# A change to a kernel

A Trainium2 kernel in raw Bass. Each change is traced through the code before it is run; then its result is given, and at the end why.

## The inputs

From the reference program:

~~~python
kernel_name = 'mk_flamingo_gated_d1_seqx_r8_5054a7'
~~~

The reference program's inputs, by name, type and shape:

~~~text
x: float32 [8, 128, 512]
ctx_4096: float32 [8, 128, 512]
mask_BxSxS2_bk0: bool [8, 128, 128]
g_xattn: float32 [1]
g_ffn: float32 [1]
L0_xattn_position_bias: float32 [32, 128, 128]
L0_xattn_ln_weight: float32 [512]
L0_xattn_w_q: float32 [4096, 512]
L0_xattn_w_k: float32 [4096, 512]
L0_xattn_w_v: float32 [4096, 512]
L0_xattn_w_out: float32 [512, 4096]
L0_ffn_router_w: float32 [512, 16]
L0_ffn_router_b: float32 [16]
L0_ffn_router_bias: float32 [16]
L0_ffn_ew1: float32 [16, 512, 128]
L0_ffn_eb1: float32 [16, 128]
L0_ffn_ew2: float32 [16, 512, 128]
L0_ffn_eb2: float32 [16, 128]
L0_ffn_ew3: float32 [16, 128, 512]
L0_ffn_eb3: float32 [16, 512]
L0_ffn_sw1: float32 [512, 256]
L0_ffn_sb1: float32 [256]
L0_ffn_sw2: float32 [512, 256]
L0_ffn_sb2: float32 [256]
L0_ffn_sw3: float32 [256, 512]
L0_ffn_sb3: float32 [512]
~~~

## The kernel

This version passes the check below. Parts that the changes do not touch are left out, as marked.

~~~python
from contextlib import ExitStack
import concourse.bass as bass
from concourse import mybir
F32 = mybir.dt.float32
F32R = mybir.dt.float32r
I32 = mybir.dt.int32
U8 = mybir.dt.uint8
ALU = mybir.AluOpType
ACT = mybir.ActivationFunctionType
AX = mybir.AxisListType
P = 128
B = 8
D = 512
C = D // P
T = B * P
H = 32
G = 4
NG = H // G
HALF = T // 2
BH = B // 2
E = 16
EG = 4
EM = E // EG
SH = 2
# ... lines 25 to 30 stand in the diff
EPS = 1e-5
BIG = 1e30
def need(eng, sem, count):
    if not isinstance(count, int) or count > 0:
        eng.wait_ge(sem, count)
def build(nc, x, ctxT, mask, gains, pbias, lnw, wqk, wv, wo, sw12, sw3, ew12, eb12, ew3, rw, rb, b3, out):
    with ExitStack() as stack:
        base = (nc.sbuf_base + 63) // 64 * 64
        top = [0]
        def place(name, shape, dtype, at=None):
            size = 1
            for n in shape[1:]:
                size *= n
            size = (size * (1 if dtype == U8 else 4) + 31) // 32 * 32
            if at is None:
                at, top[0] = top[0], top[0] + size
            return nc.alloc_sbuf_tensor_at(name, shape, dtype, offset=base + at)
        def room(size):
            at, top[0] = top[0], top[0] + size
            return at
        at_ctx_hi, at_ctx_lo = room(C * T * 4), room(C * T * 4)
# ... lines 52 to 65 left out
        acc = place("acc", [P, B, D], F32)
# ... lines 67 to 70 left out
        at_v = room(B * G * P * 4)
# ... lines 72 to 75 left out
        at_qk = room(2 * T * 4)
# ... lines 77 to 86 left out
        ident = place("ident", [P, P], F32)
        gain = place("gain", [P, 2], F32)
# ... lines 89 to 98 left out
        rms_scale = place("rms_scale", [P, B], F32)
# ... lines 100 to 106 stand in the diff
        rw_hi = place("rw_hi", [P, C, E], F32R)
# ... lines 108 to 113 left out
        x2n = place("x2n", [P, B, D], F32, at_v)
        x_res = place("x_res", [P, B, D], F32, at_wv)
        w12_hi, w12_lo, w12_raw, w3_hi, w3_lo, w3_raw = [], [], [], [], [], []
# ... lines 117 to 126 left out
        hT_hi = [place(f"hT_hi{n}", [P, T], F32R, at_attn + n * T * 4) for n in range(SH)]
        hT_lo = [place(f"hT_lo{n}", [P, T], F32R, at_attn + (SH + n) * T * 4) for n in range(SH)]
        silu = place("silu", [P, 2, HALF], F32, at_attn + 2 * SH * T * 4)
        hT = place("hT", [P, 2, HALF], F32, at_attn + (2 * SH + 1) * T * 4)
        at_b3 = at_attn + (2 * SH + 2) * T * 4
        b3_raw = place("b3_raw", [3 * GP, D], F32, at_b3)
        b3_s = place("b3_s", [3 * GP, D], F32R, at_b3 + D * 4)
        logitsT = place("logitsT", [E, T], F32, at_b3 + 2 * D * 4)
        gT = place("gT", [3 * GP, T], F32R, at_b3 + 2 * D * 4)
# ... lines 136 to 152 stand in the diff
            for n in shape[1:]:
                size *= n
            at, cursor[0] = cursor[0], cursor[0] + (size + 31) // 32 * 32
# ... lines 156 to 162 stand in the diff
        cum = small("cum", [P, B + 1, E])
        masks_before = small("masks_before", [P, 2 * B, E])
        at_sums = cursor[0]
        sums = [small(f"sums{n}", [P, 2 * B, E]) for n in range(2)]
        blocks_i = small("blocks_i", [P, E], I32)
# ... lines 168 to 179 stand in the diff
        owner = small("owner", [1, NS], I32)
        round_up_i = small("round_up_i", [1, 2], I32)
# ... lines 182 to 186 left out
        ps_job = [bank("ps_job0"), bank("ps_job1")]
        ps_score = [bank("ps_score0"), bank("ps_score1")]
        ps_turn = [bank("ps_turn0"), bank("ps_turn1")]
        ps_attn = [bank("ps_attn0"), bank("ps_attn1")]
        ps_first_v = ps_job + ps_turn + ps_score + ps_attn
# ... lines 192 to 202 stand in the diff
        ctx_in = [sem(f"ctx_in{c}") for c in range(C)]
        x_in = [sem(f"x_in{t}") for t in range(B)]
        mask_in, gain_in, lnw_in, wv_in, wo_in = map(sem, ("mask_in", "gain_in", "lnw_in", "wv_in", "wo_in"))
        wqk_in = [sem("wqk_in0"), sem("wqk_in1")]
        pos_in = [sem("pos_in0"), sem("pos_in1")]
        x_res_in, rw_in, rb_in, b3_in = map(sem, ("x_res_in", "rw_in", "rb_in", "b3_in"))
# ... lines 209 to 217 stand in the diff
        wqk_hi_done, wqk_split = sem("wqk_hi_done"), sem("wqk_split")
# ... lines 219 to 221 left out
        w3_hi_done, w3_split = sem("w3_hi_done"), sem("w3_split")
        rw_split = sem("rw_split")
        x_normed, residual_added, shift_ready, logits_copied, logitsT_psum = map(
            sem, ("x_normed", "residual_added", "shift_ready", "logits_copied", "logitsT_psum"))
        ident_done, mask_done, gain_done = sem("ident_done"), sem("mask_done"), sem("gain_done")
        rank_done, rms_ready, ln_ready = map(sem, ("rank_done", "rms_ready", "ln_ready"))
        var_ready, rstd_ready, half_done = sem("var_ready"), sem("rstd_ready"), sem("half_done")
        xn_ready, xT_psum, xT_hi_done, xT_split = map(sem, ("xn_ready", "xT_psum", "xT_hi_done", "xT_split"))
# ... lines 230 to 238 left out
        h_psum, silu_done, h_gated, h_hi_done, h_split = map(
            sem, ("h_psum", "silu_done", "h_gated", "h_hi_done", "h_split"))
        gT_psum, gT_sbuf, shared_psum, shared_added = map(
# ... lines 242 to 265 stand in the diff
                sp.dma_start(ctx_raw[:, c], ctxT[:, c]).then_inc(ctx_in[c], 16)
                sp.dma_start(wv_raw[:, c], wv[0, :, c]).then_inc(ctx_in[c], 16)
            for t in range(B):
                sp.dma_start(acc[:, t], x[t]).then_inc(x_in[t], 16)
            sp.dma_start(wqk_raw[:, 0], wqk[0]).then_inc(wqk_in[0], 16)
            def load_step(g, j, first):
# ... lines 272 to 275 left out
                need(sp, bias_ready, i - 1)
# ... lines 277 to 284 stand in the diff
            sp.dma_start(rw_raw[:], rw).then_inc(rw_in, 16)
            sp.dma_start(rb_s[:], rb.partition_broadcast(P)).then_inc(rb_in, 16)
            sp.wait_ge(const_done, 1)
# ... lines 288 to 295 left out
            for n in range(SH):
                sp.dma_start(w12_raw[n][:], sw12[n]).then_inc(w12_in[n], 16)
# ... lines 298 to 300 left out
            for n in range(0, E, E // 4):
                sp.dma_start(ew12_s[:, n:n + E // 4], ew12[n:n + E // 4].rearrange("e p c k -> p e c k"))\
# ... lines 303 to 350 stand in the diff
            nc.gpsimd.memset(ident[:], 0.0).then_inc(ident_done, 1)
# ... lines 352 to 361 stand in the diff
            pool.wait_ge(half_done, 1)
            def to_minus_half(dst, src, count):
                pool.wait_ge(var_ready, count)
# ... lines 365 to 387 left out
            nc.gpsimd.iota(rank_i[:], pattern=[[0, B], [-1, E]], base=E, channel_multiplier=0).then_inc(rank_done, 1)
            nc.gpsimd.iota(block_no_i[:], pattern=[[1, NS]], base=0, channel_multiplier=0).then_inc(rank_done, 1)
            nc.gpsimd.memset(gates[:, 0:1, :], 1.0).then_inc(rank_done, 1)
            nc.gpsimd.memset(gates3[:], 0.0).then_inc(rank_done, 1)
            nc.gpsimd.iota(round_up_i[:], pattern=[[-1, 2]], base=1, channel_multiplier=0).then_inc(rank_done, 1)
# ... lines 393 to 435 stand in the diff
                n = len(pairs)
                for k, (l_hi, l_lo, r_hi, r_lo) in enumerate(pairs):
                    nc.tensor.matmul(psum, l_lo, r_hi, start=(k == 0), stop=False)
                    nc.tensor.matmul(psum, l_hi, r_lo, start=False, stop=False)
                    last = nc.tensor.matmul(psum, l_hi, r_hi, start=False, stop=(closed and k == n - 1))
                return last
            def cols(t, w=P):
                return slice(t * w, (t + 1) * w)
# ... lines 444 to 595 left out
            def shared_h(n, which, half, chunks=range(C)):
# ... lines 597 to 603 stand in the diff
                    nc.tensor.matmul(psum[:], w_hi, xT_lo[:, c, tok], start=False, stop=False)
                    last = nc.tensor.matmul(psum[:], w_hi, xT_hi[:, c, tok], start=False, stop=(c == C - 1))
                if C - 1 in chunks:
                    last.then_inc(h_psum, 1)
# ... lines 608 to 622 left out
            def turn_logits(half):
                pe.wait_ge(logits_copied, half + 1)
                for t in range(BH * half, BH * (half + 1)):
                    last = nc.tensor.transpose(ps_turn[0][:, cols(t, E)], logitsT[:, cols(t)], ident[0:E, 0:E])
# ... lines 627 to 631 left out
            shared_h(0, 1, 1)
            pe.wait_ge(w12_split, 2)
# ... lines 634 to 641 stand in the diff
                             start=True, stop=False)
            nc.tensor.matmul(ps_score[1][:, 0:B * E], ones[:], cum[:, 0:B].rearrange("p t e -> p (t e)"),
# ... lines 644 to 649 stand in the diff
                for b in range(BH):
# ... lines 651 to 717 stand in the diff
            act.dma_start(lnw_s[:], lnw.partition_broadcast(P)).then_inc(lnw_in, 16)
            act.dma_start(mask_u8[:], mask.rearrange("b q k -> q b k")).then_inc(mask_in, 16)
            def copy(dst, src):
                return nc.scalar.activation(dst, src, ACT.Copy)
            def tokens_hi(t, n, psum):
                act.wait_ge(xT_psum, n + 1)
# ... lines 724 to 815 left out
            for half in range(2):
                act.wait_ge(logitsT_psum, half + 1)
# ... lines 818 to 852 stand in the diff
            links = [0]
            def chain(ins):
                links[0] += 1
                ins.then_inc(dve_chain, 1)
                dve.wait_ge(dve_chain, links[0])
            def split(hi, lo, raw, in_sem, in_count, hi_sem, done_sem, count):
# ... lines 859 to 999 left out
# ... lines 1000 to 1015 stand in the diff
                chain(V.tensor_reduce(ones[0][:], src[:], AX.X, ALU.max))
                chain(V.tensor_tensor(tiles[0][:], src[:], along(ones[0][:], n), ALU.is_equal))
# ... lines 1018 to 1034 left out
            V.tensor_tensor(logits[:], ps_turn[0][:, 0:B * E].rearrange("p (t e) -> p t e", t=B),
                            rb_s[:, 0].unsqueeze(1).broadcast_to([P, B, E]), ALU.add).then_inc(logits_read, 1)
# ... lines 1037 to 1046 stand in the diff
            chain(V.reciprocal(r1[2][:], r1[1][:]))
# ... lines 1048 to 1057 stand in the diff
            chain(V.tensor_tensor(kept[:].rearrange("p t (g m) -> p (t g) m", g=EG),
                                  scores[:].rearrange("p t (g m) -> p (t g) m", g=EG),
                                  rg[9][:].rearrange("p t g -> p (t g)").unsqueeze(2).broadcast_to([P, B * EG, EM]),
                                  ALU.add))
            picked = pick_two(kept, rt[9], rank[:], rt[3:9], r1[3:7], E)
# ... lines 1063 to 1073 left out
            V.tensor_copy(gates3[:, :, 0, 0:E + 1], by_tile(gates_hi)).then_inc(gates_done, 1)
# ... lines 1075 to 1082 stand in the diff
            V.tensor_copy(nblocks[:], blocks_i[:])
# ... lines 1084 to 1091 left out
            chain(V.scalar_tensor_tensor(
                out=slots[:], in0=first_slot[:].unsqueeze(1).broadcast_to([P, B, E]), scalar=float(P),
# ... lines 1094 to 1141 stand in the diff
           L0_ffn_sw1, L0_ffn_sb1, L0_ffn_sw2, L0_ffn_sb2, L0_ffn_sw3, L0_ffn_sb3):
# ... lines 1143 to 1145 left out
    def chunks(wT, width):
# ... lines 1147 to 1182 left out
    for name in arrays:
        a = arrays[name] = np.ascontiguousarray(arrays[name])
        args.append(nc.dram_tensor(f"{name}_dram", a.shape, mybir.dt.from_np(a.dtype), kind="ExternalInput").ap())
# ... lines 1186 to 1189 left out
~~~

## The check

Each version is built for the chip and then run in the instruction-level simulator with its race detector on. The run must end, and the outputs must be finite and agree with the reference within bounds. A version can fail by a data race, a semaphore race, a deadlock, NaN or inf, wrong values, a read of memory that it has not written, or a refusal by the build. The simulator fills memory that was never written with NaN and refuses most reads of bytes that still belong to an earlier tile.

## Change 1, to the kernel above

~~~diff
--- before.py
+++ after.py
@@ -25,6 +25,7 @@
 TOP = 2
 NB = (TOP * T + E * (P - 1)) // P
 NS = NB + 1
+XB = 4
 assert NS == H
 GP = 32
 W12 = 2 * C * P
@@ -100,7 +101,13 @@
         rms_shift = place("rms_shift", [P, B], F32)
         rms = place("rms", [P, B], F32)
         minus_half = place("minus_half", [P, B], F32)
-        zeros = place("zeros", [P, D], F32)
+        at_row_no = room((P + NS) * 4)
+        token_of = place("token_of", [P, NS], I32)
+        gate_of = place("gate_of", [P, NS], F32)
+        token_no = place("token_no", [P, B], F32)
+        slot_at = place("slot_at", [P, TOP * B], I32)
+        base_i = place("base_i", [P, TOP * B], I32)
+        gate_hi, gate_lo = place("gate_hi", [P, TOP * B], F32R), place("gate_lo", [P, TOP * B], F32)
         ones = place("ones", [P, P], F32)
         before = place("before", [P, P], F32)
         rw_raw = place("rw_raw", [P, C, E], F32)
@@ -136,17 +143,28 @@
         assert at_ctx_hi + E * W12 * 4 <= at_xT
         ew12_s = place("ew12_s", [P, E, C, 2 * P], F32, at_ctx_hi)
         w3_s = place("w3_s", [P, E, D], F32, at_xT)
-        cursor = [at_qk]
-        def two(name, cols):
-            at, cursor[0] = cursor[0], cursor[0] + 2 * cols * 4
-            return [place(f"{name}{n}", [P, cols], F32, at + n * cols * 4) for n in range(2)]
-        xb, xbT, y_out, bias_b, h_b = (two("xb", D), two("xbT", D), two("y_out", D), two("bias_b", 2 * P),
-                                       two("h_b", 2 * P))
-        assert cursor[0] <= at_qk + SH * (2 * W12 + 8) * 4
+        at_w12 = [at_qk + n * (2 * W12 + 8) * 4 for n in range(SH)]
+        at = at_w12[0]
+        block_hot = place("block_hot", [P, TOP * B, NS], F32, at)
+        token_part = place("token_part", [P, TOP * B, NS], F32R, at + TOP * B * NS * 4)
+        gate_part = place("gate_part", [P, TOP * B, 2, NS], F32R, at + 2 * TOP * B * NS * 4)
+        assert at + 4 * TOP * B * NS * 4 <= at_w12[0] + 2 * W12 * 4
+        row_hot = place("row_hot", [P, TOP * B, P], F32R, at_w12[1])
+        assert TOP * B * P * 4 <= 2 * W12 * 4
+        cursor = [at_w12[0]]
+        def several(name, cols, count=2):
+            at, cursor[0] = cursor[0], cursor[0] + count * cols * 4
+            return [place(f"{name}{n}", [P, cols], F32, at + n * cols * 4) for n in range(count)]
+        xbT, y_out = several("xbT", D), several("y_out", D)
+        assert cursor[0] <= at_w12[0] + 2 * W12 * 4
+        cursor = [at_w12[1]]
+        h_b, silu_b, h_gate_b, hT_b = (several("h_b", 2 * P), several("silu_b", P), several("h_gate_b", P),
+                                       several("hT_b", P))
+        assert cursor[0] <= at_w12[1] + 2 * W12 * 4
         cursor = [at_attn + 2 * SH * T * 4]
-        silu_b, h_gate_b, hT_b = two("silu_b", P), two("h_gate_b", P), two("hT_b", P)
+        xb = several("xb", D, XB)
         assert cursor[0] <= at_attn + (2 * SH + 2) * T * 4
-        y_pick = place("y_pick", [P, TOP, B, D], F32, at_ctx_hi)
+        bias_all = place("bias_all", [P, E, 2 * P], F32, at_v)
         cursor = [at_wo]
         def small(name, shape, dtype=F32):
             size = 4
@@ -156,7 +174,9 @@
             return place(name, shape, dtype, at)
         gates = small("gates", [P, 1 + E, B])
         gates3 = small("gates3", [P, B, 3, GP])
-        rt = [small(f"rt{n}", [P, B, E]) for n in range(11)]
+        rt = [small(f"rt{n}", [P, B, E]) for n in range(3)]
+        at_rt3 = cursor[0]
+        rt += [small(f"rt{n}", [P, B, E]) for n in range(3, 11)]
         rg = [small(f"rg{n}", [P, B, EG]) for n in range(10)]
         r1 = [small(f"r1_{n}", [P, B]) for n in range(7)]
         rank_i = small("rank_i", [P, B, E], I32)
@@ -168,12 +188,18 @@
         scan = [small(f"scan{n}", [P, E // 2 + E]) for n in range(2)]
         nblocks = small("nblocks", [P, E])
         first_slot = small("first_slot", [P, E])
-        slot_f = [small(f"slot_f{n}", [P, B]) for n in range(TOP)]
-        slot_i = [small(f"slot_i{n}", [P, B], I32) for n in range(TOP)]
-        gate_raw = small("gate_raw", [P, TOP, B])
-        gate_f = small("gate_f", [P, TOP, B])
+        slot_f = small("slot_f", [P, TOP * B])
+        slot_i = small("slot_i", [P, TOP * B], I32)
+        block_i, row_i = small("block_i", [P, TOP * B], I32), small("row_i", [P, TOP * B], I32)
+        block_f, row_f = small("block_f", [P, TOP * B]), small("row_f", [P, TOP * B])
+        gate_raw = small("gate_raw", [P, TOP * B])
         block_no_i = small("block_no_i", [1, NS], I32)
         block_no = small("block_no", [1, NS])
+        row_no = place("row_no", [P, P], F32, at_row_no)
+        row_no_i = place("row_no_i", [P, P], I32, at_rt3)
+        slot_no_i = place("slot_no_i", [P, NS], I32, at_rt3 + P * 4)
+        token_no_i = place("token_no_i", [P, B], I32, at_rt3 + (P + NS) * 4)
+        slot_no = place("slot_no", [P, NS], F32, at_row_no + P * 4)
         gates_hi = place("gates_hi", [P, 1 + E, B], F32R, at_sums)
         ended = place("ended", [1, NS, E], F32, at_sums)
         owner_f = small("owner_f", [1, NS])
@@ -192,11 +218,12 @@
         ps_out = ps_job + ps_score
         ps_x = ps_turn + ps_score + ps_attn + ps_turn
         ps_x2 = ps_turn * (B // 2)
+        ps_y = [ps_job[0], ps_job[1], ps_attn[0], ps_attn[1]]
         ps_h1 = [ps_job[0], ps_attn[0]]
         ps_h2 = [ps_job[1], ps_attn[1]]
-        x_slots = nc.dram_tensor("x_slots", (NS * P, D), F32, kind="Internal").ap()
+        x_rows = nc.dram_tensor("x_rows", (T, D), F32, kind="Internal").ap()
         y_slots = nc.dram_tensor("y_slots", (NS * P, D), F32, kind="Internal").ap()
-        x_slot_blocks = x_slots.rearrange("(b p) d -> b p d", p=P)
+        x_row_blocks = x_rows.rearrange("(b p) d -> b p d", p=P)
         y_slot_blocks = y_slots.rearrange("(b p) d -> b p d", p=P)
         def sem(name):
             return stack.enter_context(nc.semaphore(name))
@@ -209,9 +236,8 @@
         w12_in = [sem("w12_in0"), sem("w12_in1")]
         w3_in = [sem("w3_in0"), sem("w3_in1")]
         ew12_in, ew3_in = sem("ew12_in"), sem("ew3_in")
-        xb_in = [sem("xb_in0"), sem("xb_in1")]
-        bias_b_in = [sem("bias_b_in0"), sem("bias_b_in1")]
-        cleared, scattered = sem("cleared"), sem("scattered")
+        xb_in = [sem(f"xb_in{n}") for n in range(XB)]
+        bias_in, x_rows_in, cleared = sem("bias_in"), sem("x_rows_in"), sem("cleared")
         y_stored = [sem("y_stored0"), sem("y_stored1")]
         y_pick_in = [sem(f"y_pick_in{t}") for t in range(B)]
         ctx_hi_done, ctx_split = sem("ctx_hi_done"), sem("ctx_split")
@@ -242,24 +268,17 @@
             sem, ("gT_psum", "gT_sbuf", "shared_psum", "shared_added"))
         const_done, counts_ready, rank_psum, slots_ready, owner_ready = map(
             sem, ("const_done", "counts_ready", "rank_psum", "slots_ready", "owner_ready"))
+        tokens_hot, token_psum, token_ready, gates_hot, gate_psum = map(
+            sem, ("tokens_hot", "token_psum", "token_ready", "gates_hot", "gate_psum"))
+        h2_done = sem("h2_done")
         xbT_psum, xbT_sbuf, hb_psum, hb_biased, silu_b_done, hb_gated, hbT_psum, hbT_sbuf, yb_psum, yb_sbuf = map(
             sem, ("xbT_psum", "xbT_sbuf", "hb_psum", "hb_biased", "silu_b_done", "hb_gated", "hbT_psum",
                   "hbT_sbuf", "yb_psum", "yb_sbuf"))
-        gate_raw_ready, stores_known, gate_ready, y_scaled, first_added = map(
-            sem, ("gate_raw_ready", "stores_known", "gate_ready", "y_scaled", "first_added"))
+        stores_known, gate_ready = map(sem, ("stores_known", "gate_ready"))
         b3_hi_done, b3_split, gates_hi_done = map(sem, ("b3_hi_done", "b3_split", "gates_hi_done"))
-        final_ready, stored = sem("final_ready"), sem("stored")
+        stored = sem("stored")
         dve_chain = sem("dve_chain")
         block = stack.enter_context(nc.Block())
-        def pair_loop(eng, step):
-            step(0, 0, -1)
-            step(1, 1, 0)
-            step(2, 0, 0)
-            with eng.Fori(1, NB // 2 - 2) as pair:
-                step(2 * pair + 1, 1, pair)
-                step(2 * pair + 2, 0, pair)
-            for b in range(NB - 4, NB):
-                step(b, b % 2, (b - 1) // 2)
         @block.sync
         def _(sp):
             for c in range(C):
@@ -277,8 +296,8 @@
                 sp.dma_start(pos_bias[:, j % 2], pbias[i]).then_inc(pos_in[j % 2], 16)
                 need(sp, qk_psum, 4 * i)
                 sp.dma_start(wqk_raw[:, (j + 1) % 2], wqk[i + 1]).then_inc(wqk_in[(j + 1) % 2], 16)
-                sp.dma_start(x_slot_blocks[i], zeros[:]).then_inc(cleared, 16)
-                sp.dma_start(y_slot_blocks[i], zeros[:]).then_inc(cleared, 16)
+                sp.dma_start(y_slot_blocks[i].rearrange("p (c k) -> p c k", c=C),
+                             ones[:].unsqueeze(1).broadcast_to([P, C, P])).then_inc(cleared, 16)
                 if j == 2:
                     need(sp, o_psum, B * g)
                     sp.dma_start(wo_raw[:], wo[g]).then_inc(wo_in, 16)
@@ -303,48 +322,25 @@
                   .then_inc(ew12_in, 16)
             sp.wait_ge(o_psum, B * NG)
             sp.dma_start(b3_raw[:], b3).then_inc(b3_in, 16)
-            def load_x(b, k):
-                sp.dma_start(xb[k][:], x_slot_blocks[b]).then_inc(xb_in[k], 16)
-            def owner_of(b):
-                return sp.value_load(owner[0:1, bass.ds(b, 1)], min_val=0, max_val=E - 1)
-            def load_bias(e, k):
-                sp.dma_start(bias_b[k][:], eb12[e].partition_broadcast(P)).then_inc(bias_b_in[k], 16)
-            def store_y(b, k):
+            for t in range(B):
+                sp.wait_ge(xn_ready, B + t + 1)
+                sp.dma_start(x_row_blocks[t], x2n[:, t]).then_inc(x_rows_in, 16)
+            sp.wait_ge(x_rows_in, 16 * B)
+            sp.wait_ge(xT_psum, 2 * B)
+            sp.dma_start(bias_all[:], eb12.partition_broadcast(P)).then_inc(bias_in, 16)
+            sp.wait_ge(h_psum, 4 * SH)
+            for n in range(4):
+                some = slice(n * E // 4, (n + 1) * E // 4)
+                if n == 0:
+                    sp.wait_ge(logitsT_psum, 2)
+                sp.dma_start(w3_s[:, some], ew3[some].rearrange("e p d -> p e d")).then_inc(ew3_in, 16)
+            sp.wait_ge(cleared, 16 * NS)
+            for b in range(NB):
                 sp.wait_ge(yb_sbuf, b + 1)
-                sp.dma_start(y_slot_blocks[b], y_out[k][:]).then_inc(y_stored[k], 16)
-            def block_step(b, k, pair):
-                static = isinstance(b, int)
-                if not (static and b + 1 >= NB):
-                    e = owner_of(b + 1)
-                    need(sp, hb_biased, b)
-                    load_bias(e, 1 - k)
-                if not (static and b + 4 >= NB):
-                    sp.wait_ge(xbT_psum, b + 3)
-                    load_x(b + 4, k)
-                if not (static and b == 0):
-                    store_y(b - 1, 1 - k)
-            sp.wait_ge(h_psum, 4 * SH)
-            def load_w3(n):
-                some = slice(n * E // 4, (n + 1) * E // 4)
-                sp.dma_start(w3_s[:, some], ew3[some].rearrange("e p d -> p e d")).then_inc(ew3_in, 16)
-            load_w3(0)
-            load_w3(1)
-            load_w3(2)
-            sp.wait_ge(h_gated, 2 * SH)
-            sp.wait_ge(owner_ready, 1)
-            load_bias(owner_of(0), 0)
-            sp.wait_ge(scattered, 16 * TOP * B)
-            load_x(0, 0)
-            load_x(1, 1)
-            for k in range(2):
-                sp.wait_ge(xbT_psum, k + 1)
-                load_x(k + 2, k)
-            load_w3(3)
-            pair_loop(sp, block_step)
-            store_y(NB - 1, (NB - 1) % 2)
-            for t in range(B):
-                sp.wait_ge(final_ready, t + 1)
-                sp.dma_start(out[t], y_pick[:, 1, t]).then_inc(stored, 16)
+                sp.dma_start(y_slot_blocks[b], y_out[b % 2][:]).then_inc(y_stored[b % 2], 16)
+            for t in range(B // 2, B):
+                sp.wait_ge(y_pick_in[t], 16 * TOP)
+                sp.dma_start(out[t], acc[:, t]).then_inc(stored, 16)
             sp.wait_ge(stored, 16 * B)
         @block.gpsimd
         def _(pool):
@@ -352,10 +348,9 @@
             pool.wait_ge(ident_done, 1)
             nc.gpsimd.affine_select(out=ident[:], in_=ident[:], compare_op=ALU.not_equal, fill=1.0,
                                     base=0, pattern=[[-1, P]], channel_multiplier=1).then_inc(ident_done, 1)
-            nc.gpsimd.memset(zeros[:], 0.0).then_inc(const_done, 1)
             nc.gpsimd.memset(ones[:], 1.0).then_inc(const_done, 1)
             nc.gpsimd.memset(before[:], 1.0).then_inc(const_done, 1)
-            pool.wait_ge(const_done, 3)
+            pool.wait_ge(const_done, 2)
             nc.gpsimd.affine_select(out=before[:], in_=before[:], compare_op=ALU.is_gt, fill=0.0,
                                     base=0, pattern=[[1, P]], channel_multiplier=-1).then_inc(const_done, 1)
             nc.gpsimd.memset(minus_half[:], -0.5).then_inc(half_done, 1)
@@ -393,43 +388,61 @@
             for n in range(2):
                 nc.gpsimd.memset(scan[n][:, 0:E // 2], 0.0).then_inc(rank_done, 1)
             nc.gpsimd.memset(cum[:, 0, :], 0.0).then_inc(rank_done, 1)
+            nc.gpsimd.iota(row_no_i[:], pattern=[[1, P]], base=0, channel_multiplier=0).then_inc(rank_done, 1)
+            nc.gpsimd.iota(slot_no_i[:], pattern=[[1, NS]], base=0, channel_multiplier=0).then_inc(rank_done, 1)
+            nc.gpsimd.iota(token_no_i[:], pattern=[[P, B]], base=0, channel_multiplier=1).then_inc(rank_done, 1)
             for padded in (masks_before, sums[0], sums[1]):
                 nc.gpsimd.memset(padded[:, 0:B], 0.0).then_inc(rank_done, 1)
-            pool.wait_ge(xn_ready, 2 * B)
-            pool.wait_ge(cleared, 2 * 16 * NS)
-            for n in range(TOP):
-                pool.wait_ge(slots_ready, n + 1)
-                for t in range(B):
-                    nc.gpsimd.indirect_dma_start(
-                        out=x_slots, out_offset=bass.IndirectOffsetOnAxis(ap=slot_i[n][:, t:t + 1], axis=0),
-                        in_=x2n[:, t], in_offset=None, bounds_check=NB * P - 1, oob_is_err=False).then_inc(scattered, 16)
-            pool.wait_ge(shared_added, B)
-            pool.wait_ge(gate_raw_ready, 1)
+            def gate_h(n, half):
+                k = 2 * n + half
+                pool.wait_ge(silu_done, k + 1)
+                pool.wait_ge(h2_done, k + 1)
+                nc.gpsimd.tensor_tensor(hT[:, half], hT[:, half], silu[:, half], ALU.mult).then_inc(h_gated, 1)
+            def h_lo(n, half):
+                k = 2 * n + half
+                pool.wait_ge(h_hi_done, k + 1)
+                tok = slice(half * HALF, (half + 1) * HALF)
+                nc.gpsimd.tensor_tensor(hT_lo[n][:, tok], hT[:, half], hT_hi[n][:, tok],
+                                        ALU.subtract).then_inc(h_split, 1)
+            for n in range(SH):
+                gate_h(n, 0)
+                h_lo(n, 0)
+                gate_h(n, 1)
+                h_lo(n, 1)
+            def load_x(b):
+                nc.gpsimd.indirect_dma_start(
+                    out=xb[b % XB][:], out_offset=None, in_=x_rows,
+                    in_offset=bass.IndirectOffsetOnAxis(ap=token_of[:, b:b + 1], axis=0),
+                    bounds_check=T - 1, oob_is_err=False).then_inc(xb_in[b % XB], 16)
+            pool.wait_ge(h_split, 2 * SH)
+            pool.wait_ge(x_rows_in, 16 * B)
+            pool.wait_ge(token_ready, 1)
+            for b in range(NB):
+                if b >= XB:
+                    pool.wait_ge(xbT_psum, b - XB + 1)
+                load_x(b)
             pool.wait_ge(stores_known, 1)
             stores = [pool.value_load(stores_i[0:1, k:k + 1], min_val=P, max_val=16 * NB) for k in range(2)]
             for k in range(2):
                 pool.wait_ge(y_stored[k], stores[k])
-            nc.gpsimd.tensor_tensor(gate_f[:].rearrange("p n t -> p (n t)"), gate_raw[:].rearrange("p n t -> p (n t)"),
-                                    gain[:, 1:2].broadcast_to([P, TOP * B]), ALU.mult).then_inc(gate_ready, 1)
-            def pick_up(t):
-                for n in range(TOP):
-                    nc.gpsimd.indirect_dma_start(
-                        out=y_pick[:, n, t], out_offset=None, in_=y_slots,
-                        in_offset=bass.IndirectOffsetOnAxis(ap=slot_i[n][:, t:t + 1], axis=0),
-                        bounds_check=NB * P - 1, oob_is_err=False).then_inc(y_pick_in[t], 16)
-            def add_first(t):
+            nc.gpsimd.tensor_tensor(slot_at[:], base_i[:], row_i[:], ALU.add).then_inc(slots_ready, 1)
+            pool.wait_ge(shared_added, B)
+            pool.wait_ge(slots_ready, 1)
+            def pick_up(n, t):
+                nc.gpsimd.indirect_dma_start(
+                    out=acc[:, t], out_offset=None, in_=y_slots,
+                    in_offset=bass.IndirectOffsetOnAxis(ap=slot_at[:, n * B + t:n * B + t + 1], axis=0),
+                    bounds_check=NB * P - 1, oob_is_err=True, compute_op=ALU.add).then_inc(y_pick_in[t], 16)
+            def store_out(t):
                 pool.wait_ge(y_pick_in[t], 16 * TOP)
-                nc.gpsimd.tensor_tensor(y_pick[:, 0, t], y_pick[:, 0, t], gate_f[:, 0, t:t + 1].broadcast_to([P, D]),
-                                        ALU.mult).then_inc(y_scaled, 1)
-                pool.wait_ge(y_scaled, t + 1)
-                nc.gpsimd.tensor_tensor(acc[:, t], acc[:, t], y_pick[:, 0, t], ALU.add).then_inc(first_added, 1)
-            pool.wait_ge(gate_ready, 1)
+                pool.dma_start(out[t], acc[:, t]).then_inc(stored, 16)
             for t in range(B):
-                pick_up(t)
-                if t >= 2:
-                    add_first(t - 2)
-            for t in range(B - 2, B):
-                add_first(t)
+                pick_up(0, t)
+            for t in range(B):
+                pool.wait_ge(y_pick_in[t], 16)
+                pick_up(1, t)
+                if 2 <= t < 2 + B // 2:
+                    store_out(t - 2)
         @block.tensor
         def _(pe):
             def three(psum, pairs, closed=True):
@@ -597,7 +610,7 @@
                 tok = cols(half, HALF)
                 psum = (ps_h1, ps_h2)[which][half]
                 if n:
-                    pe.wait_ge((silu_done, h_gated)[which], half + 1)
+                    pe.wait_ge((silu_done, h2_done)[which], half + 1)
                 for c in chunks:
                     w_hi, w_lo = w12_hi[n][:, which, c], w12_lo[n][:, which, c]
                     nc.tensor.matmul(psum[:], w_lo, xT_hi[:, c, tok], start=(c == 0), stop=False)
@@ -634,8 +647,7 @@
             shared_h(1, 0, 0)
             shared_h(1, 1, 0)
             shared_h(1, 0, 1)
-            shared_h(1, 1, 1)
-            pe.wait_ge(const_done, 4)
+            pe.wait_ge(const_done, 3)
             pe.wait_ge(counts_ready, 1)
             masks = rt[10]
             nc.tensor.matmul(ps_score[1][:, 0:B * E], before[:], masks[:].rearrange("p t e -> p (t e)"),
@@ -644,6 +656,7 @@
                              start=False, stop=True)
             nc.tensor.matmul(ps_score[1][:, B * E:(B + 1) * E], ones[:], cum[:, B],
                              start=True, stop=True).then_inc(rank_psum, 1)
+            shared_h(1, 1, 1)
             pe.wait_ge(gates_done, 3)
             pe.wait_ge(logits_read, 1)
             for half in range(2):
@@ -651,67 +664,91 @@
                     last = nc.tensor.transpose((ps_score, ps_turn)[half][0][0:3 * GP, cols(b)],
                                                gates3[:, BH * half + b].rearrange("p n e -> p (n e)"), ident[:])
                 last.then_inc(gT_psum, 1)
-            for n in range(SH):
-                pe.wait_ge(w3_split, n + 1)
-            for t in range(B):
+            def shared_y(t):
                 if t % 4 == 0:
                     pe.wait_ge(h_split, 2 * (SH - 1) + t // 4 + 1)
-                if t < 2:
-                    pe.wait_ge((silu_done, h_gated)[t], 2 * SH - 1)
+                if t < 4:
+                    pe.wait_ge((silu_done, h2_done)[t % 2], 2 * SH - 1 + t // 2)
                 else:
-                    pe.wait_ge(shared_added, t - 1)
-                three(ps_job[t % 2][:], [(hT_hi[n][:, cols(t)], hT_lo[n][:, cols(t)], w3_hi[n][:], w3_lo[n][:])
-                                         for n in range(SH)], closed=False)
+                    pe.wait_ge(shared_added, t - 3)
+                three(ps_y[t % 4][:], [(hT_hi[n][:, cols(t)], hT_lo[n][:, cols(t)], w3_hi[n][:], w3_lo[n][:])
+                                       for n in range(SH)], closed=False)
                 if t == 0:
                     pe.wait_ge(gT_sbuf, 2)
                     pe.wait_ge(b3_split, 2)
-                nc.tensor.matmul(ps_job[t % 2][:], gT[:, cols(t)], b3_s[:], start=False, stop=True)\
+                nc.tensor.matmul(ps_y[t % 4][:], gT[:, cols(t)], b3_s[:], start=False, stop=True)\
                   .then_inc(shared_psum, 1)
-            def turn_x(b, k, loads):
-                pe.wait_ge(xb_in[k], 16 * loads)
-                need(pe, xbT_sbuf, b - 1)
+            def slot_table(psum, part, k0=0, k1=TOP * B):
+                for k in range(TOP * B):
+                    last = nc.tensor.matmul(psum, row_hot[:, k], part[:, k], start=(k == 0), stop=(k == TOP * B - 1))
+                return last
+            for n in range(SH):
+                pe.wait_ge(w3_split, n + 1)
+            shared_y(0)
+            shared_y(1)
+            pe.wait_ge(tokens_hot, 1)
+            slot_table(ps_turn[1][:, 0:NS], token_part).then_inc(token_psum, 1)
+            shared_y(2)
+            shared_y(3)
+            pe.wait_ge(gates_hot, 1)
+            slot_table(ps_turn[1][:, 2 * NS:4 * NS], gate_part[:].rearrange("p k n s -> p k (n s)")).then_inc(gate_psum, 1)
+            for t in range(4, B):
+                shared_y(t)
+            def turn_x(b):
+                k = b % 2
+                pe.wait_ge(xb_in[b % XB], 16 * (b // XB + 1))
+                if b >= 2:
+                    pe.wait_ge(xbT_sbuf, b - 1)
                 for c in range(C):
-                    last = nc.tensor.transpose(ps_turn[k][:, cols(c)], xb[k][:, cols(c)], ident[:])
+                    last = nc.tensor.transpose(ps_turn[k][:, cols(c)], xb[b % XB][:, cols(c)], ident[:])
                 last.then_inc(xbT_psum, 1)
-            def turn_h(b, k):
+            def turn_h(b):
+                k = b % 2
                 pe.wait_ge(hb_gated, b + 1)
-                need(pe, hbT_sbuf, b - 1)
+                if b >= 2:
+                    pe.wait_ge(hbT_sbuf, b - 1)
                 nc.tensor.transpose(ps_score[k][:, 0:P], h_gate_b[k][:], ident[:]).then_inc(hbT_psum, 1)
             def owner_of(b):
-                return pe.value_load(owner[0:1, bass.ds(b, 1)], min_val=0, max_val=E - 1)
-            def block_y(b, k, e):
-                pe.wait_ge(hbT_sbuf, b + 1)
-                need(pe, yb_sbuf, b - 1)
-                nc.tensor.matmul(ps_job[k][:], hT_b[k][:], w3_s[:, e], start=True, stop=True).then_inc(yb_psum, 1)
-            def block_step(b, k, pair):
-                static = isinstance(b, int)
-                later = not (static and b == 0)
-                e = owner_of(b)
-                pe.wait_ge(xbT_sbuf, b + 1)
-                need(pe, hb_biased, b - 1)
-                for c in range(C):
+                return pe.value_load(owner[0:1, b:b + 1], min_val=0, max_val=E - 1)
+            def block_h(b, e, chunks):
+                k = b % 2
+                for c in chunks:
                     last = nc.tensor.matmul(ps_attn[k][:, 0:2 * P], xbT[k][:, cols(c)], ew12_s[:, e, c],
                                             start=(c == 0), stop=(c == C - 1))
-                    if c == 1 and later:
-                        turn_h(b - 1, 1 - k)
-                last.then_inc(hb_psum, 1)
-                e_before = owner_of(b - 1) if not static and k == 1 else held[0]
-                held[0] = e
-                if not (static and b + 2 >= NB):
-                    turn_x(b + 2, k, pair + 2 + (1 - k))
-                if later:
-                    if static and b == 1:
-                        pe.wait_ge(ew3_in, 16 * 4)
-                    block_y(b - 1, 1 - k, e_before)
+                return last
+            def block_y(b, e):
+                k = b % 2
+                pe.wait_ge(hbT_sbuf, b + 1)
+                if b >= 2:
+                    pe.wait_ge(yb_sbuf, b - 1)
+                nc.tensor.matmul(ps_job[k][:], hT_b[k][:], w3_s[:, e], start=True, stop=True).then_inc(yb_psum, 1)
             pe.wait_ge(owner_ready, 1)
             pe.wait_ge(ew12_in, 16 * 4)
-            turn_x(0, 0, 1)
-            turn_x(1, 1, 1)
+            turn_x(0)
+            pe.wait_ge(gate_ready, 1)
+            turn_x(1)
             pe.wait_ge(shared_added, B)
-            held = [None]
-            pair_loop(pe, block_step)
-            turn_h(NB - 1, 0)
-            block_y(NB - 1, 0, held[0])
+            owners = [owner_of(0)]
+            for b in range(NB):
+                pe.wait_ge(xbT_sbuf, b + 1)
+                if b >= 2:
+                    pe.wait_ge(hb_biased, b - 1)
+                if b == 0:
+                    block_h(b, owners[b], range(C)).then_inc(hb_psum, 1)
+                else:
+                    block_h(b, owners[b], range(2))
+                    turn_h(b - 1)
+                    block_h(b, owners[b], range(2, C)).then_inc(hb_psum, 1)
+                if b + 1 < NB:
+                    owners.append(owner_of(b + 1))
+                if b + 2 < NB:
+                    turn_x(b + 2)
+                if b == 1:
+                    pe.wait_ge(ew3_in, 16 * 4)
+                if b >= 1:
+                    block_y(b - 1, owners[b - 1])
+            turn_h(NB - 1)
+            block_y(NB - 1, owners[NB - 1])
         @block.scalar
         def _(act):
             act.dma_start(gain[:], gains.partition_broadcast(P)).then_inc(gain_in, 16)
@@ -818,35 +855,48 @@
                 copy(logitsT[:, half * HALF:(half + 1) * HALF], ps_score[half][0:E, :]).then_inc(logits_copied, 1)
             act.wait_ge(router_in, 1)
             nc.scalar.activation(rt[1][:], rt[1][:], ACT.Exp).then_inc(router_exp, 1)
+            def hidden(n, half):
+                k = 2 * n + half
+                act.wait_ge(h_psum, 2 * k + 1)
+                if n:
+                    act.wait_ge(h_split, k - 1)
+                nc.scalar.activation(silu[:, half], ps_h1[half][:], ACT.Silu,
+                                     bias=w12_raw[n][:, W12:W12 + 1]).then_inc(silu_done, 1)
+                act.wait_ge(h_psum, 2 * k + 2)
+                nc.scalar.activation(hT[:, half], ps_h2[half][:], ACT.Identity,
+                                     bias=w12_raw[n][:, W12 + 1:W12 + 2]).then_inc(h2_done, 1)
+            def hidden_hi(n, half):
+                act.wait_ge(h_gated, 2 * n + half + 1)
+                copy(hT_hi[n][:, half * HALF:(half + 1) * HALF], hT[:, half]).then_inc(h_hi_done, 1)
             for n in range(SH):
                 for half in range(2):
-                    act.wait_ge(h_psum, 4 * n + 2 * half + 1)
-                    nc.scalar.activation(silu[:, half], ps_h1[half][:], ACT.Silu,
-                                         bias=w12_raw[n][:, W12:W12 + 1]).then_inc(silu_done, 1)
-                    act.wait_ge(h_gated, 2 * n + half + 1)
-                    copy(hT_hi[n][:, half * HALF:(half + 1) * HALF], hT[:, half]).then_inc(h_hi_done, 1)
+                    hidden(n, half)
+                    hidden_hi(n, half)
             for half in range(2):
                 act.wait_ge(gT_psum, half + 1)
                 copy(gT[:, half * HALF:(half + 1) * HALF], (ps_score, ps_turn)[half][0][0:3 * GP, :]).then_inc(gT_sbuf, 1)
-            def take_xbT(b, k):
+            def take_xbT(b):
+                k = b % 2
                 act.wait_ge(xbT_psum, b + 1)
                 copy(xbT[k][:], ps_turn[k][:]).then_inc(xbT_sbuf, 1)
-            def take_y(b, k, stores):
+            def take_y(b):
+                k = b % 2
                 act.wait_ge(yb_psum, b + 1)
-                need(act, y_stored[k], 16 * stores)
-                copy(y_out[k][:], ps_job[k][:]).then_inc(yb_sbuf, 1)
-            def block_step(b, k, pair):
-                static = isinstance(b, int)
+                if b >= 2:
+                    act.wait_ge(y_stored[k], 16 * (b // 2))
+                nc.scalar.activation(y_out[k][:], ps_job[k][:], ACT.Copy,
+                                     scale=gate_of[:, b:b + 1]).then_inc(yb_sbuf, 1)
+            take_xbT(0)
+            take_xbT(1)
+            for b in range(NB):
+                k = b % 2
                 act.wait_ge(hb_biased, b + 1)
                 nc.scalar.activation(silu_b[k][:], h_b[k][:, 0:P], ACT.Silu).then_inc(silu_b_done, 1)
-                if not (static and b + 2 >= NB):
-                    take_xbT(b + 2, k)
-                if not (static and b == 0):
-                    take_y(b - 1, 1 - k, pair)
-            take_xbT(0, 0)
-            take_xbT(1, 1)
-            pair_loop(act, block_step)
-            take_y(NB - 1, 0, NB // 2)
+                if b + 2 < NB:
+                    take_xbT(b + 2)
+                if b >= 1:
+                    take_y(b - 1)
+            take_y(NB - 1)
         @block.vector
         def _(dve):
             V = nc.vector
@@ -1000,16 +1050,6 @@
             w12_lo_part(1, 2)
             for n in range(SH):
                 w3_lo_part(n, n + 1)
-            def gate_h(n, half):
-                dve.wait_ge(h_psum, 4 * n + 2 * half + 2)
-                need(dve, h_split, 2 * (n - 1) + half + 1 if n else 0)
-                dve.wait_ge(silu_done, 2 * n + half + 1)
-                V.scalar_tensor_tensor(out=hT[:, half], in0=ps_h2[half][:], scalar=w12_raw[n][:, W12 + 1:W12 + 2],
-                                       in1=silu[:, half], op0=ALU.add, op1=ALU.mult).then_inc(h_gated, 1)
-            def h_lo(n, half):
-                dve.wait_ge(h_hi_done, 2 * n + half + 1)
-                tok = slice(half * HALF, (half + 1) * HALF)
-                V.tensor_tensor(hT_lo[n][:, tok], hT[:, half], hT_hi[n][:, tok], ALU.subtract).then_inc(h_split, 1)
             def along(a, n):
                 return a.unsqueeze(2).broadcast_to([P, B, n])
             def pick_first(src, rank, tiles, ones, n):
@@ -1037,10 +1077,13 @@
             dve.wait_ge(logits_read, 1)
             chain(V.tensor_reduce(r1[0][:], logits[:], AX.X, ALU.max))
             V.tensor_tensor(shifted[:], logits[:], along(r1[0][:], E), ALU.subtract).then_inc(router_in, 1)
-            dve.wait_ge(rank_done, 11)
+            dve.wait_ge(rank_done, 14)
             rank = rt[2]
             V.tensor_copy(block_no[:], block_no_i[:])
             V.tensor_copy(round_up[:], round_up_i[:])
+            V.tensor_copy(row_no[:], row_no_i[:])
+            V.tensor_copy(slot_no[:], slot_no_i[:])
+            V.tensor_copy(token_no[:], token_no_i[:])
             chain(V.tensor_copy(rank[:], rank_i[:]))
             dve.wait_ge(router_exp, 1)
             chain(V.tensor_reduce(r1[1][:], shifted[:], AX.X, ALU.add))
@@ -1048,10 +1091,8 @@
             chain(V.tensor_tensor(shifted[:], shifted[:], along(r1[2][:], E), ALU.mult))
             scores = rt[0]
             chain(V.tensor_tensor(scores[:], shifted[:], rb_s[:, 1].unsqueeze(1).broadcast_to([P, B, E]), ALU.add))
-            gate_h(0, 0)
             chain(V.tensor_reduce(rg[0][:], scores[:].rearrange("p t (g m) -> p t g m", g=EG), AX.X, ALU.max))
             one, two = pick_two(rg[0], rg[1], rank[:, :, 0:EG], rg[2:8], r1[3:7], EG)
-            gate_h(0, 1)
             chain(V.tensor_tensor(rg[8][:], one[:], two[:], ALU.add))
             chain(V.tensor_scalar(rg[9][:], rg[8][:], -1.0, BIG, ALU.add, ALU.mult))
             kept = rt[1]
@@ -1075,8 +1116,6 @@
             V.tensor_copy(gates3[:, :, 2, 0:E + 1], by_tile(gates_hi)).then_inc(gates_done, 1)
             V.tensor_tensor(gates3[:, :, 1, 0:E + 1], by_tile(gates), by_tile(gates_hi),
                             ALU.subtract).then_inc(gates_done, 1)
-            h_lo(0, 0)
-            h_lo(0, 1)
             dve.wait_ge(rank_psum, 1)
             chain(V.tensor_scalar(blocks_i[:], ps_score[1][:, B * E:(B + 1) * E], float(P - 1), None, ALU.add))
             chain(V.tensor_scalar(blocks_i[:], blocks_i[:], P.bit_length() - 1, None, ALU.arith_shift_right))
@@ -1094,48 +1133,76 @@
                 in1=ps_score[1][:, 0:B * E].rearrange("p (t e) -> p t e", t=B), op0=ALU.mult, op1=ALU.add))
             for n in range(TOP):
                 chain(V.tensor_tensor(rt[9][:], picked[n][:], slots[:], ALU.mult))
-                chain(V.tensor_reduce(slot_f[n][:], rt[9][:], AX.X, ALU.add))
-                V.tensor_copy(slot_i[n][:], slot_f[n][:]).then_inc(slots_ready, 1)
-            gate_h(1, 0)
-            h_lo(1, 0)
+                chain(V.tensor_reduce(slot_f[:, n * B:(n + 1) * B], rt[9][:], AX.X, ALU.add))
+            chain(V.tensor_copy(slot_i[:], slot_f[:]))
+            V.tensor_scalar(block_i[:], slot_i[:], P.bit_length() - 1, None, ALU.arith_shift_right)
+            chain(V.tensor_scalar(row_i[:], slot_i[:], P - 1, None, ALU.bitwise_and))
+            V.tensor_scalar(base_i[:], slot_i[:], -P, None, ALU.bitwise_and)
+            V.tensor_copy(block_f[:], block_i[:])
+            chain(V.tensor_copy(row_f[:], row_i[:]))
+            dve.wait_ge(h_psum, 4 * SH)
+            chain(V.tensor_tensor(block_hot[:], slot_no[:].unsqueeze(1).broadcast_to([P, TOP * B, NS]),
+                                  block_f[:].unsqueeze(2).broadcast_to([P, TOP * B, NS]), ALU.is_equal))
+            for n in range(TOP):
+                some = slice(n * B, (n + 1) * B)
+                V.tensor_tensor(token_part[:, some], block_hot[:, some],
+                                token_no[:].unsqueeze(2).broadcast_to([P, B, NS]), ALU.mult)
+            dve.wait_ge(silu_done, 2 * SH)
+            dve.wait_ge(h2_done, 2 * SH)
+            V.tensor_tensor(row_hot[:], row_no[:].unsqueeze(1).broadcast_to([P, TOP * B, P]),
+                            row_f[:].unsqueeze(2).broadcast_to([P, TOP * B, P]), ALU.is_equal).then_inc(tokens_hot, 1)
+            for n in range(TOP):
+                chain(V.tensor_tensor(rt[9][:], picked[n][:], scores[:], ALU.mult))
+                chain(V.tensor_reduce(gate_raw[:, n * B:(n + 1) * B], rt[9][:], AX.X, ALU.add))
+            chain(V.tensor_copy(gate_hi[:], gate_raw[:]))
+            chain(V.tensor_tensor(gate_lo[:], gate_raw[:], gate_hi[:], ALU.subtract))
+            def add_shared(t):
+                dve.wait_ge(shared_psum, t + 1)
+                V.scalar_tensor_tensor(out=acc[:, t], in0=ps_y[t % 4][:], scalar=gain[:, 1:2], in1=acc[:, t],
+                                       op0=ALU.mult, op1=ALU.add).then_inc(shared_added, 1)
+            add_shared(0)
+            dve.wait_ge(token_psum, 1)
+            V.tensor_copy(token_of[:], ps_turn[1][:, 0:NS]).then_inc(token_ready, 1)
+            for n, part in enumerate((gate_hi, gate_lo)):
+                last = V.tensor_tensor(gate_part[:, :, n], block_hot[:],
+                                       part[:].unsqueeze(2).broadcast_to([P, TOP * B, NS]), ALU.mult)
+            last.then_inc(gates_hot, 1)
+            add_shared(1)
             chain(V.tensor_tensor(ended[:], block_no[:].unsqueeze(2).broadcast_to([1, NS, E]),
                                   end[0:1].unsqueeze(1).broadcast_to([1, NS, E]), ALU.is_ge))
             chain(V.tensor_reduce(owner_f[:], ended[:], AX.X, ALU.add))
             V.tensor_scalar(owner[:], owner_f[:], float(E - 1), None, ALU.min).then_inc(owner_ready, 1)
-            gate_h(1, 1)
-            h_lo(1, 1)
+            add_shared(2)
             chain(V.tensor_tensor(stores_i[:], round_up[:], end[0:1, E - 1:E].broadcast_to([1, 2]), ALU.add))
             chain(V.tensor_scalar(stores_i[:], stores_i[:], 1, None, ALU.arith_shift_right))
             V.tensor_scalar(stores_i[:], stores_i[:], 4, None, ALU.logical_shift_left).then_inc(stores_known, 1)
-            for n in range(TOP):
-                chain(V.tensor_tensor(rt[9][:], picked[n][:], scores[:], ALU.mult))
-                last = V.tensor_reduce(gate_raw[:, n], rt[9][:], AX.X, ALU.add)
-                if n == 0:
-                    chain(last)
-            last.then_inc(gate_raw_ready, 1)
-            for t in range(B):
-                dve.wait_ge(shared_psum, t + 1)
-                V.scalar_tensor_tensor(out=acc[:, t], in0=ps_job[t % 2][:], scalar=gain[:, 1:2], in1=acc[:, t],
-                                       op0=ALU.mult, op1=ALU.add).then_inc(shared_added, 1)
-            def take_hT(b, k):
+            add_shared(3)
+            dve.wait_ge(gate_psum, 1)
+            chain(V.tensor_scalar(gate_of[:], ps_turn[1][:, 2 * NS:3 * NS], gain[:, 1:2], None, ALU.mult))
+            V.scalar_tensor_tensor(out=gate_of[:], in0=ps_turn[1][:, 3 * NS:4 * NS], scalar=gain[:, 1:2],
+                                   in1=gate_of[:], op0=ALU.mult, op1=ALU.add).then_inc(gate_ready, 1)
+            for t in range(4, B):
+                add_shared(t)
+            def owner_of(b):
+                return dve.value_load(owner[0:1, b:b + 1], min_val=0, max_val=E - 1)
+            def take_hT(b):
+                k = b % 2
                 dve.wait_ge(hbT_psum, b + 1)
                 V.tensor_copy(hT_b[k][:], ps_score[k][:, 0:P]).then_inc(hbT_sbuf, 1)
-            def block_step(b, k, pair):
-                if not (isinstance(b, int) and b == 0):
-                    take_hT(b - 1, 1 - k)
+            dve.wait_ge(owner_ready, 1)
+            dve.wait_ge(bias_in, 16)
+            owners = [owner_of(0)]
+            for b in range(NB):
+                k = b % 2
+                if b >= 1:
+                    take_hT(b - 1)
                 dve.wait_ge(hb_psum, b + 1)
-                dve.wait_ge(bias_b_in[k], 16 * (pair + 2 - k))
-                V.tensor_tensor(h_b[k][:], ps_attn[k][:, 0:2 * P], bias_b[k][:], ALU.add).then_inc(hb_biased, 1)
+                V.tensor_tensor(h_b[k][:], ps_attn[k][:, 0:2 * P], bias_all[:, owners[b]], ALU.add).then_inc(hb_biased, 1)
+                if b + 1 < NB:
+                    owners.append(owner_of(b + 1))
                 dve.wait_ge(silu_b_done, b + 1)
                 V.tensor_tensor(h_gate_b[k][:], silu_b[k][:], h_b[k][:, P:2 * P], ALU.mult).then_inc(hb_gated, 1)
-            pair_loop(dve, block_step)
-            take_hT(NB - 1, 0)
-            dve.wait_ge(gate_ready, 1)
-            for t in range(B):
-                dve.wait_ge(y_pick_in[t], 16 * TOP)
-                dve.wait_ge(first_added, t + 1)
-                V.scalar_tensor_tensor(out=y_pick[:, 1, t], in0=y_pick[:, 1, t], scalar=gate_f[:, 1, t:t + 1],
-                                       in1=acc[:, t], op0=ALU.mult, op1=ALU.add).then_inc(final_ready, 1)
+            take_hT(NB - 1)
 def kernel(x, ctx_4096, mask_BxSxS2_bk0, g_xattn, g_ffn, L0_xattn_position_bias, L0_xattn_ln_weight,
            L0_xattn_w_q, L0_xattn_w_k, L0_xattn_w_v, L0_xattn_w_out, L0_ffn_router_w, L0_ffn_router_b,
            L0_ffn_router_bias, L0_ffn_ew1, L0_ffn_eb1, L0_ffn_ew2, L0_ffn_eb2, L0_ffn_ew3, L0_ffn_eb3,
~~~

### Trace

1. Hunks in order.
- Constants and places: XB=4; `zeros` goes; `token_of`, `gate_of`, `token_no`, `slot_at`, `base_i`, `gate_hi`, `gate_lo` come.
- Overlays: `block_hot`, `token_part`, `gate_part`, `row_hot`, then `xbT`, `y_out`, `h_b`, `silu_b`, `h_gate_b`, `hT_b` on the w12 areas; `xb` on silu/hT; `bias_all` on `at_v`; integer iotas on `at_rt3`.
- DRAM: `x_rows` replaces `x_slots`. `ps_y` has four banks. New semaphores.
- SP: clears from `ones`, stores x rows, one bias load, unrolled stores, half of the outputs.
- Pool: three iotas, `gate_h`/`h_lo`, x gathers, accumulating gathers, half of the outputs.
- PE: `shared_h(1,1,1)` moved, slot tables, unrolled expert loop.
- ACT: evacuates h2 and scales y by `gate_of`.
- DVE: slot tables, interleaved `add_shared`, `bias_all` indexed by owner.

2. Space. NB = 4080//128 = 31, NS = 32. `zeros` gave back 2048 B; the new places take 640+128+128+32+64+64+64+64 = 1184 B. `block_hot`, `token_part` and `gate_part` take 2048+2048+4096 = 8192 = 2*W12*4, equal to the assert. `row_hot` is 16*128*4 = 8192, also equal. `xbT`+`y_out` = 8192; the `h_b` group is 5120. `xb` is 4*2048 = 8192, ending exactly at the assert. In the `at_wo` area the growth is 448-256 = 192 B; its bound is on a left-out line.

3. Counts. `rank_done`: 5 + 2 (scan) + 1 (cum) + 3 (padded) = 11, plus three iotas = 14, as DVE waits. `const_done`: ones, before, affine = 3; Pool waits 2, PE 3. SP's wait for 1 now means `ones`, the first memset, which is what the clears read. Clears give 16 per i over 32 values: 16*NS.

4. Are the iotas at `at_rt3` lost before they are read? They occupy 672 B of rt3/rt4. DVE copies them to `row_no`, `slot_no`, `token_no` right after the wait for 14; the printed use of `rt[3:9]` is in `pick_two`, later on the same queue and behind the chained copy to `rank`, whose wait covers these copies.

5. Hidden layer. ACT `hidden(0,0)` raises silu_done and h2_done to 1; Pool multiplies, h_gated=1; ACT `hidden_hi`; Pool `h_lo`, h_split=1. `hidden(1,0)` has k=2 and waits h_split 1; `hidden(1,1)` waits 2, so silu/hT are free when rewritten. Pool and ACT walk the halves in one order, so no cycle. PE `shared_h(1,1,half)` waits h2_done half+1, the new reader of that bank.

6. Can DVE's wait `h_psum, 4 * SH` hang? `shared_h(1,1,1)` follows the rank matmuls, which need `counts_ready`, set earlier by DVE. The rank matmuls do not wait for anything DVE does after `h_psum`. It moves forward. At h_psum 8 all w12 weights have been read; n=0 biases were read too, since the n=1 matmuls waited for silu_done/h2_done. `row_hot` waits for both at 4.

7. `shared_y` banks: t=0 job0 silu_done 3; t=1 job1 h2_done 3; t=2 attn0 silu_done 4; t=3 attn1 h2_done 4; t=4 shared_added 1; t=7 shared_added 4. Each is the last reader of that bank.

8. Slot tables share `ps_turn[1]`: tokens in columns 0..31, gates in 64..127. The second `start=True` clears the bank's written bits but not data, as the Trainium skill's PSUM page says, and the token columns are no longer accumulated. Does PE write while DVE reads the bank? PE waits `gates_hot`, which follows the `token_of` copy in DVE order. `turn_x(1)`, the next writer, waits `gate_ready`, raised after both `gate_of` reads. Each slot has at most one nonzero term; token numbers to 1023 need ten significant bits; the gate is split hi/lo. Empty slots give token 0 and gate 0. The Trainium skill does not give float32r's mantissa; the kernel's hi/lo scheme with it fits more than ten bits.

9. Overlays again. `xbT[0]` covers `block_hot`: its last reader is DVE's gate_part, before `owner_ready`, which PE waits for before `turn_x(0)`; ACT writes after xbT_psum 1. `xbT[1]`, `y_out` and the `h_b` group cover tables that PE read earlier; matmuls complete in program order. `xb` covers silu/hT: Pool waits h_split 4, after the last reads by Pool and ACT. `bias_all` (16384 B) covers `x2n`: SP waits `x_rows_in` 128 and `xT_psum` 16. Who increments `xn_ready` is left out.

10. Expert loop. Load b=4 waits xbT_psum 1, so xb[0] has been read; PE at b=4 waits xb_in[0] 32; last, b=30, waits xbT_psum 27 and xb_in[2] 128. One load per slot is in flight. `take_y(2)` waits y_stored[0] 16; `take_y(30)` waits 240. `block_y(0)` runs at b=1 after ew3_in 64. Before its first store SP waits only for h_psum, logitsT_psum and cleared, so ACT cannot be stuck on it. Pool's gather loop feeds PE and nothing DVE needs afterwards waits for Pool.

11. The final sum. `slot_at = base_i + row_i` equals the slot number: (s & -128)+(s & 127). Both are written on DVE before `stores_known`. Is the immediate -128 legal? In raw-bit mode an immediate is a raw 32-bit pattern per the Trainium skill's DVE operand page; nothing printed refutes it. Accumulating DMA from Pool is the permitted queue. `pick_up(1,t)` waits y_pick_in[t] 16, so the two read-modify-writes of `acc[:, t]` are ordered. Pool stores t=0..3 (loop t=2..5), SP 4..7, each after 32; total 128. Ones left in unused slots are never picked. y stores come after `cleared`, in SP's order.

12. New operands: `scale=gate_of[:, b:b+1]` is a [P,1] pointer; Identity takes a [P,1] bias; Pool touches only SBUF. `value_load` is kept 31 times on PE and on DVE; register pressure is the one build matter the printed code does not settle.

13. Weighing. No fault follows from the printed lines. The riskiest access is the accumulating gather into `acc`, closed by `pool.wait_ge(y_pick_in[t], 16)` and `shared_added, B`. Remaining doubt is at the build: retained registers and the left-out `at_wo` bound. The forecast is a pass.

Verdict before the run: it passes the check (chance of passing: 70 in 100).

### Result

The version failed with a semaphore race.

~~~text
SemaphoreRace: SP (I-464) increments semaphore 237:stored from 64 to 80 and is not ordered after Pool (I-6356)'s wait for it >= 64, which can be met by Pool (I-815) (incremented it to 64) and also by this update: on hardware the wait may pass after either.
~~~

## Trying a fix

SP (I-464) raises `stored` from 64 to 80; Pool (I-6356) waits for at least 64, and Pool (I-815) raised it to 64. No printed Pool line waits for `stored`. That wait fits the stores Pool issued: `store_out` runs for t = 0 to 3, and 4 * 16 = 64. The change splits the outputs, so SP's stores of t = 4 to 7 add another 64 to the same semaphore. The one that the message reports follows neither Pool's wait nor all the increments it counts, so it could meet the wait with Pool stores in flight. The repair must give Pool's stores semaphores that only Pool raises. `y_pick_in[t]` serves, needing no new semaphore: two gathers make 32, the store makes 48. SP then waits for 48 on the first four and 64 on `stored`. No other printed DMA semaphore is shared between queues.

~~~diff
--- before.py
+++ after.py
@@ -342,5 +342,7 @@
                 sp.wait_ge(y_pick_in[t], 16 * TOP)
                 sp.dma_start(out[t], acc[:, t]).then_inc(stored, 16)
-            sp.wait_ge(stored, 16 * B)
+            for t in range(B // 2):
+                sp.wait_ge(y_pick_in[t], 16 * (TOP + 1))
+            sp.wait_ge(stored, 16 * (B - B // 2))
         @block.gpsimd
         def _(pool):
@@ -436,5 +438,5 @@
             def store_out(t):
                 pool.wait_ge(y_pick_in[t], 16 * TOP)
-                pool.dma_start(out[t], acc[:, t]).then_inc(stored, 16)
+                pool.dma_start(out[t], acc[:, t]).then_inc(y_pick_in[t], 16)
             for t in range(B):
                 pick_up(0, t)
~~~

`stored` is now raised only by SP and ends at 64. Each of the first four `y_pick_in` is raised only by Pool: the store follows Pool's wait for 32, so its rise to 48 cannot meet that wait early. SP reads 32 only on the last four. No space or semaphore is added. The message came near the end of the program, so a hidden fault or wrong values remain the smaller risk. Chance of passing: 82 in 100.

The patched version passed the check.

The pass confirms that splitting the counts removes the race. The patched version was not run on a chip. The patch cures the fault: Pool's stores of t = 0 to 3 raise `y_pick_in[t]` to 48 after Pool's own wait for 32, SP's four raise `stored` to 64, and SP still waits for all eight. Both queues keep their stores, so no overlap is given up.

## Why change 1 failed

An increment that a `>=` wait does not count makes no race with that wait when it is ordered after that wait, or after the increments which the wait counted. The SP store that the message reports had neither order. Before the change SP alone raised `stored`, eight times, and its wait for `16 * B` counted all of them.

The Trainium skill's DMA page says a shared semaphore can let a wait pass before a DMA has landed, so the early pass is real on a chip. Harm is unclear: SP's last wait still needs all 128, and what Pool's wait guards is not printed.

The trace in hindsight. Step 11 stopped short at "Pool stores t=0..3 (loop t=2..5), SP 4..7, each after 32; total 128." These counts are right, but the step checked only that the sum meets SP's final wait, as if a matching total made a shared semaphore sound. That two unordered queues raise `stored` was visible in the diff. No printed Pool line contains the wait: it is known here from the message.

Step 10 also says "nothing DVE needs afterwards waits for Pool". That is false: DVE waits `hb_psum`, PE raises it after `xb_in`, and Pool's gathers raise `xb_in`. There is still no cycle there: Pool's gathers wait on `token_ready`, which DVE raises earlier, and from b = 4 on the `xbT_psum` of block b - 4, which is an earlier block.

The same step says that before its first store SP "waits only for h_psum, logitsT_psum and cleared"; the printed SP block also waits there for `o_psum`, `xn_ready`, `x_rows_in`, `xT_psum` and `yb_sbuf`, among others, so "only" is false, though these waits bring no cycle. Step 13's forecast of a pass, with the remaining doubt placed only "at the build: retained registers and the left-out `at_wo` bound", rests on the gap in step 11. Step 12 calls register pressure "the one build matter the printed code does not settle"; the `at_wo` bound, on a left-out line by step 2, is another.

To carry over. When a change spreads DMAs that raise one semaphore over two issuing queues, ask for every wait, any that no printed line shows included, whether the other queue's unordered increments could meet it; a right total is not enough.
